# A change to a kernel

A Trainium2 kernel in raw Bass. Each change is traced through the code before it is run; then its result is given, and at the end why.

## The inputs

From the reference program:

~~~python
kernel_name = 'mk_flamingo_gated_d2_seqx_r2_f53e9f'
~~~

The reference program's inputs, by name, type and shape:

~~~text
x: float32 [8, 512, 512]
ctx_1024: float32 [8, 120, 512]
mask_BxS2_ik0: int32 [8, 120]
g_xattn: float32 [2]
g_ffn: float32 [2]
L0_xattn_W_q: float32 [512, 512]
L0_xattn_W_k: float32 [512, 512]
L0_xattn_W_v: float32 [512, 512]
L0_xattn_W_o: float32 [512, 512]
L0_ffn_Wc: float32 [512, 32, 4]
L0_ffn_bc: float32 [32, 4]
L0_ffn_W1: float32 [32, 4, 512, 32]
L0_ffn_b1: float32 [32, 4, 32]
L0_ffn_W2: float32 [32, 4, 512, 32]
L0_ffn_b2: float32 [32, 4, 512]
L1_xattn_Wq: float32 [512, 512]
L1_xattn_bq: float32 [512]
L1_xattn_Wk: float32 [512, 512]
L1_xattn_bk: float32 [512]
L1_xattn_Wv: float32 [512, 512]
L1_xattn_bv: float32 [512]
L1_xattn_Wo: float32 [512, 512]
L1_xattn_bo: float32 [512]
L1_ffn_W_r: float32 [512, 512]
L1_ffn_W_k: float32 [512, 512]
L1_ffn_W_v: float32 [512, 512]
L1_ffn_mu_r: float32 [512]
L1_ffn_mu_k: float32 [512]
~~~

## The kernel

This version passes the check below. Parts that the changes do not touch are left out, as marked.

~~~python
from collections import namedtuple
from contextlib import ExitStack
import concourse.bass as bass
import numpy as np
from concourse import mybir
ALU = mybir.AluOpType
ACT = mybir.ActivationFunctionType
AX = mybir.AxisListType
F32 = mybir.dt.float32
F32R = mybir.dt.float32r
I32 = mybir.dt.int32
P = 128
B, T, D = 8, 512, 512
S2 = 120
H, DK = 16, 32
C = D // P
NT = T // P
HJ = P // DK
ES, EF, G = 128, 32, 32
NG = B * T // G
GB = T // G
GT = P // G
# ... lines 23 to 29 left out
RING = 8
def f(ap):
    return ap.bitcast(F32)
EARLY_BYTES = 56800
# ... lines 34 to 52 left out
HALF = B // 2
# ... lines 54 to 65 left out
class Place:
    def __init__(self, nc, start, end):
        self.nc, self.here, self.end, self.at = nc, start, end, {}
    def __call__(self, name, shape, dt=F32):
        at = -(-self.here // 32) * 32
        self.here = at + 4 * int(np.prod(shape[1:]))
        assert self.here <= self.end, (name, self.here - self.end)
        self.at[name] = at
        return self.nc.alloc_sbuf_tensor_at(name, shape, dt, offset=at)
    def over(self, name, shape, other, dt=F32):
        return self.nc.alloc_sbuf_tensor_at(name, shape, dt, offset=self.at[other])
class Steps:
    def __init__(self, eng, sem, base=0):
        self.eng, self.sem, self.base, self.n = eng, sem, base, 0
# ... lines 80 to 82 left out
    def link(self, ins):
        self.count(ins)
        self.eng.wait_ge(self.sem, self.base + self.n)
class Semaphores:
    def __init__(self, nc):
        self.nc, self.held = nc, []
    def __call__(self, name):
        self.held.append(self.nc.alloc_semaphore(name=name))
# ... lines 91 to 106 left out
        last = pe.matmul(out, al, bh, start=False, stop=(c == C - 1))
    return last
def keys_and_values(nc, sb, sem, bank, ctx_t, weights, biases, mask, mask_t, x, kh_d, kl_d, v_d, norms_d, following):
    N = B * S2
    HALF = N // 2
    NB, NK, NV, NX = 4, 3, 4, 2
# ... lines 113 to 117 left out
    fill = held
# ... lines 119 to 126 left out
    full = [sem(f"kv_full{i}") for i in range(NB)]
# ... lines 128 to 135 left out
    const, ve_done, rstd_done = (sem("kv_" + s) for s in ("const", "ve_done", "rstd_done"))
# ... lines 137 to 140 left out
    KEPT, MEANS, FILLS, RENEW = {7: (0, 1), 8: (2, 3)}, {9: (0, 1), 11: (2, 3)}, {12: 0, 13: 1, 14: 2, 15: 3}, 23
# ... lines 142 to 209 left out
        steps = Steps(pool, pchain)
# ... lines 211 to 260 left out
    def vector(dve):
        steps = Steps(dve, chain)
# ... lines 263 to 278 left out
        def norm(j):
            dve.wait_ge(x_in[j % NX], 16 * (j // NX + 1))
            dve.wait_ge(const, 1)
# ... lines 282 to 295 left out
        for n, (lay, kind, u) in enumerate(units):
# ... lines 297 to 303 left out
            if kind == "k":
# ... lines 305 to 307 left out
                if lay:
                    dve.scalar_tensor_tensor(out=kl[:, k, :], in0=src[:, 0:HALF], scalar=bk[:, u // 2:u // 2 + 1],
                                             in1=f(kh[:, k, :]), op0=ALU.add, op1=ALU.subtract).then_inc(k_lo, 1)
                else:
                    dve.tensor_tensor(kl[:, k, :], src[:, 0:HALF], f(kh[:, k, :]), ALU.subtract).then_inc(k_lo, 1)
            elif lay:
# ... lines 314 to 317 left out
                dve.scalar_tensor_tensor(out=vo[:, k, 0:D], in0=src[0:S2, :], scalar=vm[:, u:u + 1],
                                         in1=bvm[:, u % 2, :], op0=ALU.mult, op1=ALU.add).then_inc(v_done, 1)
# ... lines 320 to 323 left out
            if n in MEANS:
# ... lines 325 to 327 left out
                of = slice(MEANS[n][0], MEANS[n][-1] + 1)
                steps.link(dve.tensor_tensor(mean[:, of], mean[:, of],
                                             share[:, :].unsqueeze(1).broadcast_to([P, len(MEANS[n]), B]), ALU.mult))
            if n in FILLS:
# ... lines 332 to 337 left out
                dve.tensor_tensor(craw[:, c], craw[:, c], fill[:, :], ALU.add).then_inc(filled, 1)
# ... lines 339 to 346 left out
            if n == RENEW:
                for c in range(C):
                    dve.wait_ge(new_hi, c + 1)
                    dve.tensor_tensor(cl[:, c], craw[:, c], f(ch[:, c]), ALU.subtract).then_inc(new_lo, 1)
            following.begin_dve(dve, n)
    def tensor(pe):
        for n, (lay, kind, u) in enumerate(units):
# ... lines 354 to 356 left out
            if n >= NB:
                was, of, k = units[n - NB]
                pe.wait_ge(v_done if of == "v" else k_lo, 8 * was + k + 1)
# ... lines 360 to 382 left out
class Tiles:
    def __init__(self, nc, before, rooms):
        self.nc, self.rooms, self.places = nc, rooms, {}
        self.before = {name: at for place in before for name, at in place.at.items()}
    @property
    def at(self):
        return {name: at for place in self.places.values() for name, at in place.at.items()}
    def __call__(self, name, shape, dt=F32):
        for of, (skip, size), names in self.rooms:
# ... lines 392 to 396 left out
    def over(self, name, shape, other, dt=F32):
        return self.nc.alloc_sbuf_tensor_at(name, shape, dt, offset=self.at[other])
class Uses:
    def __init__(self, before, turn, last, after=(), first=None):
        self.before, self.turn, self.last, self.after = before, turn, last, after
        self.first = turn if first is None else first
    def n(self, i, kind, k):
        known = i is None or isinstance(i, int)
        names = {None: self.before, 0: self.first, B - 1: self.last, B: self.after}.get(i, self.turn) \
            if known else self.turn
        at = [x for x, name in enumerate(names) if name == kind][k]
        if i is None:
            return at
        at += len(self.before)
        if known and i == 0:
            return at
        if known and i == B:
            return at + len(self.first) + len(self.turn) * (B - 2) + len(self.last)
        return i * len(self.turn) + (at + len(self.first) - len(self.turn))
def attention(nc, lay, io, early, late, sem, eight, after, front=None, turned_place=None):
    route, merge = lay == 0, lay == 1
    if route:
        S = Uses(["score"], ["score"] * 3 + ["bc"] + ["max"] * C + ["score"], ["score"] * 3 + ["bc"])
        V = Uses(["q"] * 2, ["pv"] * C + ["q"] * 2 + ["o"] * 2, ["pv"] * C + ["o"] * 2)
# ... lines 421 to 424 left out
    else:
        S = Uses(["score"], ["score"] * 3 + ["ln1", "bc"] + ["max"] * C + ["score"],
                 ["score"] * 3 + ["bc"])
        V = Uses(["ln1"] + ["q"] * 2, ["pv"] * C + ["q"] * 2 + ["o"] * 2, ["pv"] * C + ["o"] * 2)
        W = Uses(["merge"] * 2 + ["ln1"] + ["q"] * 2, ["merge"] * 2 + ["q"] * 2 + ["o"] * 2, ["o"] * 2)
        TB = Uses(["merge"] * 2 + ["ln1"] + ["max"] * 8 + ["mt"], ["merge"] * 2 + ["mt"], [])
    M = Uses(([] if route else ["ln1"]) + ["max"] * 8, ["sum"], ["sum"])
    XS = 3 if merge else 2
    TQ = T // 4
    WV = (("w", W), ("v", V))
    TW = (("t", TB), ("w", W))
    MT = (("m", M), ("t", TB))
    FOUR = (*TW, ("v", V), ("m", M))
    n_ = lambda s: f"a{lay}_{s}"
# ... lines 439 to 445 stand in the diff
        atl=([P, C, T], F32R), pvs=([P, C, T], F32), mt=([P, T], F32R), rs=([P, TQ], F32), rx=([P, TQ], F32R),
# ... lines 447 to 453 stand in the diff
        for n in these.split():
            shape, dt = shapes[n]
            tile[n] = place(n_(n), shape, dt)
    if route:
        allot(early, "wqh wql kl mpick kbd vals pick bc mx xr wch wcl bcol tie " + small)
        allot(late, "qh ql xth xtl woh wol pr ath atl pvs mt rs rx lg gmax perm chosen xn x")
        allot(turned_place, "mr")
    else:
        allot(early, "wqh wql xth xtl rp xn permb b2h b2l bo x qh ql pvs woh wol pr ath atl kbd kl mpick vals pick bc mx "
                     "mt rs rx sums bq " + small)
    wqh, wql, woh, wol, kl, mpick, kbd, v, pick, bc, mx, ident, mhalf, gate, part, stats, mv, mark, ve, rstd, qh, ql, \
        xth, xtl, pr, ath, atl, pvs, mt, rs, rx, xn, xs = (tile[n] for n in (
            "wqh wql woh wol kl mpick kbd vals pick bc mx ident mhalf gate part stats mv mark ve rstd qh ql xth xtl pr ath "
            "atl pvs mt rs rx xn x").split())
    raw_q, raw_o = early.over(n_("raw_q"), [P, C, D], n_("wql")), late.over(n_("raw_o"), [P, C, D], n_("wol"))
    if merge:
        xs = xs[:, :, 0:NT * D].rearrange("p x (t d) -> p x t d", d=D)
    place_of = lambda j: j % XS if route else (j + 2) % XS
    if route:
        xr, mr, wch, wcl, bcol, tie, lg, gmax, perm, chosen = (tile[n] for n in (
            "xr mr wch wcl bcol tie lg gmax perm chosen").split())
        raw_c = early.over(n_("raw_c"), [P, C, ES], n_("wcl"))
        sums = pick
# ... lines 477 to 483 stand in the diff
    full, free = {k: sem(n_("full_" + k)) for k in names}, {k: sem(n_("free_" + k)) for k in names}
    x_in, x_st = sem(n_("x_in")), sem(n_("x_st"))
    k_in, kbd_in, v_in = sem(n_("k_in")), sem(n_("kbd_in")), sem(n_("v_in"))
    w_in = [sem(n_(f"w_in{i}")) for i in range(3)]
    c_in = sem(n_("c_in"))
    w_hi, w_lo = [sem(n_(f"w_hi{i}")) for i in range(2)], [sem(n_(f"w_lo{i}")) for i in range(2)]
    const = sem(n_("const"))
    e_hi, e_lo, gated = sem(n_("e_hi")), sem(n_("e_lo")), sem(n_("gated"))
    ve_done, rstd_done = sem(n_("ve_done")), sem(n_("rstd_done"))
    xt_hi, q_hi, a_hi, a_lo = (sem(n_(s)) for s in ("xt_hi", "q_hi", "a_hi", "a_lo"))
    dchain, fchain = sem(n_("dchain")), sem(n_("fchain"))
    normed, step = sem(n_("normed")), sem(n_("step"))
    if route:
        xr_in, xn_st, perm_st, chosen_st = (sem(n_(s)) for s in ("xr_in", "xn_st", "perm_st", "chosen_st"))
        centred, scaled, xt_lo = sem(n_("centred")), sem(n_("scaled")), sem(n_("xt_lo"))
        permed, yt_hi = sem(n_("permed")), sem(n_("yt_hi"))
    else:
        bo_in = sem(n_("bo_in"))
        bo_gated, bo_added, sums_done = sem(n_("bo_gated")), sem(n_("bo_added")), sem(n_("sums_done"))
        rp_in, permb_in = [sem(n_(f"rp_in{t}")) for t in range(NT)], sem(n_("permb_in"))
    last_turn = lambda i: isinstance(i, int) and i == B - 1
    first_turn = lambda i: isinstance(i, int) and i == 0
    prior = lambda i: None if first_turn(i) else i - 1
    two_ahead = lambda i: not isinstance(i, int) or i < B - 2
    def turns(eng, turn, last=1, begin=2 if route else 1):
        for i in range(begin):
            turn(i)
        with eng.Fori(begin, B - last) as i:
            turn(i)
        for i in range(B - last, B):
            turn(i)
    rows = lambda w: w.rearrange("(c p) n -> p c n", p=P)
    tokens = lambda a: a.rearrange("(t p) d -> p t d", p=P)
    def load_x(sp, j):
        sp.dma_start(xs[:, place_of(j)], tokens(io["x"][j])).then_inc(x_in, 16)
    def load_turned(sp, j):
        sp.dma_start(xr[:, :, :], rows(io["x_t"][j])).then_inc(xr_in, 16)
        sp.dma_start(mr[:, :], io["norms"][j].rearrange("p a t -> (p a t)").partition_broadcast(P)).then_inc(xr_in, 16)
    def load_keys(sp, j):
        cols = bass.ds(j * S2, S2)
        src = io["kh"].rearrange("(c j p) s -> j p c s", p=DK, j=HJ)
        for a in range(HJ):
            sp.dma_start(f(kbd[a * DK:(a + 1) * DK, :, a * S2:(a + 1) * S2]), src[a][:, :, cols])\
              .then_inc(kbd_in, 16)
        sp.dma_start(f(kl[:, :, :]), rows(io["kl"])[:, :, cols]).then_inc(k_in, 16)
    def load_v(sp, j):
        sp.dma_start(v[:, :], io["v"][bass.ds(j * S2, S2), :]).then_inc(v_in, 16)
    def load_experts(sp, j, t):
        of = 0 if isinstance(j, int) and j < HALF else 1
        src = io["rp"][of].rearrange("u (c j a t) s d -> (u c) s j t a d", c=2, a=GT, t=NT)
        for a in range(GT):
            sp.dma_start(rp[:, t, a:a + 1], src[:, :, bass.ds(j - HALF * of, 1), t, a]).then_inc(rp_in[t], 16)
    def load_perm(sp, j):
        sp.dma_start(f(permb[:, :]), io["perm"][:, bass.ds(j * T, T)]).then_inc(permb_in, 16)
# ... lines 538 to 544 left out
    def load_weights(sp):
# ... lines 546 to 548 left out
        sp.dma_start(bcol[:, :], io["bc"].rearrange("(p a) -> p a", a=1)).then_inc(c_in, 16)
        sp.dma_start(tie[:, :], io["tie"].partition_broadcast(P)).then_inc(c_in, 16)
    def load_first(sp):
        sp.wait_ge(const, 3)
        load_turned(sp, 0)
    def load_first_keys(sp):
        load_keys(sp, 0)
        load_v(sp, 0)
# ... lines 557 to 565 stand in the diff
                                          base=0, pattern=[[-1, P]], channel_multiplier=1))
            steps.link(pool.memset(mhalf[:, :], -0.5))
            steps.link(pool.memset(mx[:, :, :, :], 0.0))
            pool.drain().then_inc(const, 1)
            steps.link(pool.memset(f(kbd[:, :, :]), 0.0))
            pool.drain().then_inc(const, 1)
            if route:
# ... lines 573 to 585 stand in the diff
                                              base=-DK * j, pattern=[[-1, C], [0, S2]], channel_multiplier=1))
# ... lines 587 to 622 stand in the diff
        for c in range(C):
            act.activation(wqh[:, c], raw_q[:, c], ACT.Copy).then_inc(w_hi[0], 1)
        if route:
            act.wait_ge(w_in[2], 16)
            act.activation(wch[:, :, :], raw_c[:, :, :], ACT.Copy).then_inc(e_hi, 1)
    def query_weights_low(dve):
        low_parts(dve, 0)
        dve.wait_ge(e_hi, 1)
        dve.tensor_tensor(wcl[:, :, :], raw_c[:, :, :], f(wch[:, :, :]), ALU.subtract).then_inc(e_lo, 1)
    def output_weights_high(act):
        act.wait_ge(w_in[1], 16)
        for c in range(C):
            act.activation(woh[:, c], raw_o[:, c], ACT.Copy).then_inc(w_hi[1], 1)
    def low_parts(eng, i):
        hi, lo, raw = ((wqh, wql, raw_q), (woh, wol, raw_o))[i]
        for c in range(C):
            eng.wait_ge(w_hi[i], c + 1)
            eng.tensor_tensor(lo[:, c], raw[:, c], f(hi[:, c]), ALU.subtract).then_inc(w_lo[i], 1)
    def first_norm(pool, j, cs):
        by_token = mr[:, :].rearrange("q (p a t) -> q a t p", a=2, t=NT)
        mean, rstd_ = by_token[:, 0], by_token[:, 1]
        of = lambda c: xr[:, c].rearrange("q (t p) -> q t p", p=P)
        for c in cs:
            pool.wait_ge(xr_in, 32 * (j + 1))
            pool.tensor_tensor(of(c), of(c), mean, ALU.subtract).then_inc(centred, 1)
        for c in cs:
            pool.wait_ge(centred, C * j + c + 1)
            pool.tensor_tensor(of(c), of(c), rstd_, ALU.mult).then_inc(scaled, 1)
    def first_norm_high(act, j, cs=range(C)):
        for c in cs:
            act.wait_ge(scaled, C * j + c + 1)
            act.activation(xth[:, c], xr[:, c], ACT.Copy).then_inc(xt_hi, 1)
    def first_norm_low(dve, j, cs=range(C)):
        for c in cs:
            dve.wait_ge(xt_hi, C * j + c + 1)
            dve.tensor_tensor(xtl[:, c], xr[:, c], f(xth[:, c]), ALU.subtract).then_inc(xt_lo, 1)
# ... lines 659 to 667 left out
    def load_behind(sp, u):
        if u == 6:
            sp.wait_ge(front.cleared, 1)
# ... lines 671 to 681 left out
        if u == HALF_U + 2:
            sp.wait_ge(const, 2)
            load_keys(sp, 0)
            sp.dma_start(bo[:, :], io["bo"].partition_broadcast(P)).then_inc(bo_in, 16)
        if u == 22:
            for k, uses in TW:
                sp.wait_ge(full[k], uses.n(None, "merge", 1) + 1)
# ... lines 689 to 700 left out
    def sync(sp):
# ... lines 702 to 709 left out
        def store_perm(i):
            sp.wait_ge(permed, i)
            sp.dma_start(io["perm"][:, bass.ds((i - 1) * T, T)], perm[:, :]).then_inc(perm_st, 16)
# ... lines 713 to 715 left out
        def turn(i):
# ... lines 717 to 724 left out
            if merge and last:
# ... lines 726 to 731 left out
                sp.wait_ge(full["v"], V.n(i, "pv", 3) + 1)
                after[0].load_weight(sp, 1)
                after[0].load_x(sp, 1)
                sp.wait_ge(full["s3"], S.n(i, "bc", 0) + 1)
# ... lines 736 to 742 left out
            if merge and ahead:
                for k, uses in TW:
                    sp.wait_ge(full[k], uses.n(i, "merge", 1) + 1)
# ... lines 746 to 748 left out
            if not last:
                for b in range(HJ):
                    sp.wait_ge(full[f"s{b}"], S.n(i, "score", 2) + 1)
# ... lines 752 to 766 left out
            if not last:
                sp.wait_ge(full["v"], V.n(i, "pv", 3) + 1)
# ... lines 769 to 776 left out
        sp.wait_ge(const, 4)
        turns(sp, turn, 2, 2)
        if route:
# ... lines 780 to 784 left out
            sp.wait_ge(full["s3"], S.n(B - 1, "bc", 0) + 1)
# ... lines 786 to 789 left out
    def gpsimd(pool):
        if merge:
# ... lines 792 to 796 left out
            pool.tensor_tensor(rstd[:, :], ve[:, :], mhalf[:, :], ALU.pow).then_inc(rstd_done, 1)
        def add_bias(j):
            for t in range(NT):
                pool.wait_ge(normed, NT * j + t + 1)
                pool.tensor_tensor(xs[:, place_of(j), t], xs[:, place_of(j), t], bo[:, :], ALU.add)\
# ... lines 802 to 810 stand in the diff
            spread_tables(pool)
            weigh_sums(0)
            pool.wait_ge(bo_gated, 1)
            add_bias(0)
        def turn(i):
            last = last_turn(i)
            if route and not first_turn(i):
                power(i - 1)
            if merge and not last:
                power(i + 1)
                add_bias(i + 1)
            if merge and last:
                for k, uses in WV:
                    pool.wait_ge(full[k], uses.n(B - 2, "q", 1) + 1)
                after[0].first_token(pool)
                after[0].power(pool, 0)
                after[0].mixes_low(pool, 0, 0)
            if merge and first_turn(i):
                low_parts(pool, 1)
            for g in range(C):
                pool.wait_ge(a_hi, C * i + g + 1)
                pool.tensor_tensor(atl[:, g], pvs[:, g], f(ath[:, g]), ALU.subtract).then_inc(a_lo, 1)
            if route and two_ahead(i):
                first_norm(pool, i + 2, range(C))
            if merge and last:
                after[0].low_parts(pool, 0)
                after[0].low_parts(pool, 1)
                after[0].mixes_low(pool, 0, 1)
            if merge and not last:
                pool.wait_ge(full["m"], M.n(i, "sum", 0) + 1)
                weigh_sums(i + 1)
# ... lines 842 to 844 left out
    def scalar(act, step_of=None):
        def turned_high(i, cs):
            for c in cs:
                k, use = turned(i, c)
                act.wait_ge(full[k], use + 1)
                act.activation(xth[:, c], bank[k][:, :], ACT.Copy).then_inc(xt_hi, 1)
        def second_norm(i, cs):
            for c in cs:
                k, uses = TW[c % 2]
                act.wait_ge(full[k], uses.n(i, "ln2", c // 2) + 1)
                act.activation(ath[:, c], bank[k][:, :], ACT.Copy).then_inc(yt_hi, 1)
        def queries(i, ms):
            for m in ms:
                k, uses = WV[m % 2]
                act.wait_ge(full[k], uses.n(i, "q", m // 2) + 1)
                act.activation(qh[:, m], bank[k][:, :], ACT.Identity,
                               bias=bq[:, m:m + 1] if merge else 0.0).then_inc(q_hi, 1)
        def negated_max(i):
            act.wait_ge(full["t"], TB.n(i, "mt", 0) + 1)
            act.activation(mt[:, :], bank["t"][:, :], ACT.Copy, scale=-1.0).then_inc(free["t"], 1)
        def choices_out(i):
# ... lines 866 to 869 left out
            act.activation(after[0].chosen[:, (B - 1) * NT:B * NT] if last else chosen[:, :, :], bank["t"][:, :].rearrange("p (t e) -> p t e", t=NT), ACT.Copy)\
# ... lines 871 to 883 left out
        def turn(i):
            last, tail = last_turn(i), route and not first_turn(i)
            def exp(h):
                g, k = h // HJ, f"s{h % HJ}"
                act.wait_ge(full[k], (S.n(i, "score", g - 1) if g else S.n(prior(i), "score", -1)) + 1)
                if g >= 2:
                    act.wait_ge(full["v"], V.n(i, "pv", g - 2) + 1)
                act.activation(pr[:, h % RING, :], bank[k][0:S2, :], ACT.Exp, scale=SCALE)\
                   .then_inc(free[k], 1)
            def values(g):
                act.wait_ge(full["v"], V.n(i, "pv", g) + 1)
                act.activation(pvs[:, g], bank["v"][:, :], ACT.Copy).then_inc(free["v"], 1)
# ... lines 896 to 900 left out
            if merge and last:
# ... lines 902 to 905 left out
            if route and first_turn(i):
# ... lines 907 to 909 left out
            if merge and last:
# ... lines 911 to 918 left out
            if merge and first_turn(i):
                output_weights_high(act)
            if merge and not last:
                turned_high(i, range(C))
            if merge and last:
                after[0].mixes_high(act, 0, 0, (2, 3))
            values(3)
            if merge and last:
                after[0].high_parts(act, 0)
            if not last:
                queries(i, (0,))
            for g in range(C):
                act.wait_ge(free[f"s{g}"], S.n(i, "bc", 0) + 1)
                if merge and first_turn(i) and not g:
                    for q in (2, 3):
                        front.written(act, q)
                act.activation(ath[:, g], pvs[:, g], ACT.Copy).then_inc(a_hi, 1)
                if not last and g == 1:
                    queries(i, (1,))
            if not last:
                queries(i, (2,))
            if tail:
                choices_out(i)
            if not last:
                queries(i, (3,))
                if route and two_ahead(i):
                    first_norm_high(act, i + 2)
                negated_max(i)
            if merge and last:
# ... lines 948 to 951 left out
        def behind(act, p):
            if p == 20:
                act.wait_ge(front.cleared, 1)
            if p == 22:
                act.wait_ge(w_in[2], 16)
                act.activation(b2h[:, :], b2[:, :], ACT.Copy).then_inc(e_hi, 1)
# ... lines 958 to 983 left out
    def vector(dve, step_of=None):
        steps = Steps(dve, dchain)
# ... lines 986 to 997 left out
        def apply(x, count, to=xn):
# ... lines 999 to 1001 left out
            for t in range(NT):
                dve.tensor_scalar(to[:, t, :], x[:, t, :], mv[:, t, 0:1], rstd[:, t:t + 1],
                                  ALU.subtract, ALU.mult).then_inc(normed, 1)
        def merged(steps, i, j, t):
# ... lines 1006 to 1008 left out
            dve.wait_ge(full[k], uses.n(i, "merge", t // 2) + 1)
            xt = xs[:, place_of(j), t]
            dve.scalar_tensor_tensor(out=xt, in0=bank[k][:, :], scalar=gate[:, 1:2], in1=xt,
                                     op0=ALU.mult, op1=ALU.add).then_inc(free[k], 1)
            dve.wait_ge(free[k], uses.n(i, "merge", t // 2) + 1)
# ... lines 1014 to 1020 left out
        def second_norm(i, cs):
            for c in cs:
                k = TW[c % 2][0]
                dve.wait_ge(yt_hi, C * (i - 1) + c + 1)
                dve.tensor_tensor(atl[:, c], bank[k][:, :], f(ath[:, c]), ALU.subtract).then_inc(free[k], 1)
# ... lines 1026 to 1042 left out
        def begin(dve, n):
            if n == 22:
                steps = Steps(dve, dchain)
                dve.wait_ge(const, 1)
# ... lines 1047 to 1059 left out
        def behind(dve, p):
            if p == 20:
                dve.wait_ge(front.cleared, 1)
            if p == 26:
                steps = Steps(dve, dchain)
                dve.wait_ge(const, 1)
# ... lines 1066 to 1069 left out
                dve.tensor_tensor(b2l[:, :], b2[:, :], f(b2h[:, :]), ALU.subtract).then_inc(e_lo, 1)
# ... lines 1071 to 1084 left out
            if p == 2 * EK - 1:
                dve.wait_ge(bo_in, 16)
                dve.tensor_scalar(bo[:, :], bo[:, :], gate[:, 0:1], None, ALU.mult).then_inc(bo_gated, 1)
# ... lines 1088 to 1090 left out
        def choose(steps, i):
# ... lines 1092 to 1101 left out
            dve.tensor_tensor(grouped(perm[:, :]), grouped(lg[:, :]),
                              gmax[:, :].unsqueeze(2).broadcast_to([P, GB, G]), ALU.is_equal)\
# ... lines 1104 to 1106 left out
        def turn(i):
            last, tail = last_turn(i), route and not first_turn(i)
            steps = Steps(dve, dchain, BEFORE if first_turn(i) else BEFORE + FIRST + TURN * (i - 1))
# ... lines 1110 to 1117 left out
            elif not last:
# ... lines 1119 to 1121 left out
                if first_turn(i):
                    for q in (2, 3):
                        front.written(dve, q)
# ... lines 1125 to 1131 left out
            dve.wait_ge(full["m"], M.n(i, "sum", 0) + 1)
            steps.link(dve.reciprocal(rs[:, :], bank["m"][:, 0:TQ]))
            steps.link(dve.tensor_copy(rx[:, :], rs[:, :]))
            dve.scalar_tensor_tensor(out=rx[:, :], in0=f(rx[:, :]), scalar=part[:, 0:1], in1=rs[:, :],
                                     op0=ALU.mult, op1=ALU.add).then_inc(free["m"], 1)
            if tail:
                choose(steps, i)
            if not last:
                queries(j, (0,))
            for g in range(C):
                k = f"s{g}"
                dve.wait_ge(full[k], S.n(i, "bc", 0) + 1)
                dve.wait_ge(free["v"], V.n(i, "pv", g) + 1)
                dve.tensor_tensor(pvs[:, g], bank[k][:, :], pvs[:, g], ALU.mult).then_inc(free[k], 1)
            if not last:
                queries(j, (1, 2))
                maxima(i, 0)
                queries(j, (3,))
                maxima(i, 1)
                maxima(i, 2)
            for t in range(NT):
                k, uses = WV[t % 2]
                dve.wait_ge(full[k], uses.n(i, "o", t // 2) + 1)
                if t == 0:
                    dve.wait_ge(x_in, 16 * (i + 1))
                    if merge:
                        dve.wait_ge(bo_added, NT * (i + 1))
                xt = xs[:, place_of(i), t]
                dve.scalar_tensor_tensor(out=xt, in0=bank[k][:, :], scalar=gate[:, 0:1], in1=xt,
                                         op0=ALU.mult, op1=ALU.add).then_inc(free[k], 1)
# ... lines 1162 to 1171 left out
        dve.wait_ge(const, 4)
# ... lines 1173 to 1181 left out
    def tensor(pe, banks_read=None, step_of=None):
# ... lines 1183 to 1234 left out
        def scores(i, j, g):
# ... lines 1236 to 1242 left out
            for n, rhs in enumerate((qh[:, g], ql[:, g], qh[:, g], mt[:, :])):
                if g == 0 and n == 3:
                    pe.wait_ge(free["t"], TB.n(i, "mt", 0) + 1)
                for b in range(HJ):
                    at = slice(b * DK, (b + 1) * DK)
# ... lines 1248 to 1251 left out
        def merge_tile(i, j, t):
# ... lines 1253 to 1255 left out
            pe.wait_ge(free[k], uses.n(i, "merge", t // 2))
# ... lines 1257 to 1259 left out
            pe.wait_ge(rp_in[t], 16 * GT * (j + 1))
# ... lines 1261 to 1265 left out
        def behind(pe, p):
            if p == 20:
                pe.wait_ge(front.cleared, 1)
# ... lines 1269 to 1280 left out
            if p in MAXIMA_AT:
                r = MAXIMA_AT.index(p)
                if r == 0:
                    pe.wait_ge(kbd_in, 16 * HJ)
# ... lines 1285 to 1288 left out
            if p == 2 * EK - 1:
                pe.wait_ge(const, 4)
                front.banks(pe)
                scores(None, 0, 0)
        def begin(pe, n):
            if n == 23:
                pe.wait_ge(w_lo[0], C)
            if n in MAXIMA_AFTER:
                if n == 24:
                    pe.wait_ge(kbd_in, 16 * HJ)
# ... lines 1299 to 1305 left out
        if route:
            pe.wait_ge(const, 4)
# ... lines 1308 to 1310 left out
        def logits(i):
            pe.wait_ge(free["t"], TB.n(i, "logits", 0))
            three_passes(pe, bank["t"][:, :], lambda c: (wch[:, c, :], wcl[:, c, :]),
                         lambda c: (ath[:, c, :], atl[:, c, :]), second_ready(i)).then_inc(full["t"], 1)
        def choices(i):
            pe.wait_ge(permed, i)
            pe.wait_ge(free["t"], TB.n(i, "chosen", 0))
            for t in range(NT):
                last = pe.transpose(bank["t"][:, t * ES:(t + 1) * ES], perm[:, t * P:(t + 1) * P], ident[:, :])
            last.then_inc(full["t"], 1)
        def turn(i):
            last_, tail = last_turn(i), route and not first_turn(i)
            merging = merge and not last_
            def values(g):
                for b in range(HJ):
                    pe.wait_ge(free[f"s{b}"], (S.n(i, "score", g - 1) if g else S.n(prior(i), "score", -1)) + 1)
                if g == 0:
                    pe.wait_ge(free["m"], M.n(i, "sum", 0))
# ... lines 1329 to 1339 stand in the diff
                pe.wait_ge(free["v"], V.n(i, "pv", g))
                for a in range(HJ):
                    h = HJ * g + a
# ... lines 1343 to 1357 stand in the diff
            scores(i, i, 1)
            values(0)
            if merge and last_:
                pe.wait_ge(free["t"], TB.n(B - 2, "mt", 0) + 1)
                pe.wait_ge(free["w"], W.n(B - 2, "o", 1) + 1)
# ... lines 1363 to 1368 left out
            if merge and last_:
# ... lines 1370 to 1376 left out
            if merging:
                first_norm(i, range(C))
            values(3)
            if tail:
                pe.wait_ge(e_lo, 1)
# ... lines 1382 to 1389 stand in the diff
            if tail:
                choices(i)
            if not last_:
                pe.wait_ge(kbd_in, 16 * HJ * (i + 2))
                for t in range(NT):
# ... lines 1395 to 1398 left out
            if first_turn(i):
                pe.wait_ge(w_lo[1], C)
            if merge and last_:
                after[0].banks_back(pe)
            for t in range(NT):
                k, uses = WV[t % 2]
                pe.wait_ge(free[k], uses.n(i, "o", t // 2))
                out, cols = bank[k][:, :], slice(t * P, (t + 1) * P)
                for m in range(C):
                    if t == 0:
                        pe.wait_ge(a_lo, C * i + m + 1)
                    pe.matmul(out, ath[:, m, cols], woh[:, m, :], start=(m == 0), stop=False)
                    pe.matmul(out, ath[:, m, cols], wol[:, m, :], start=False, stop=False)
                    ins = pe.matmul(out, atl[:, m, cols], woh[:, m, :], start=False, stop=(m == C - 1))
                    if m == C - 1:
                        ins.then_inc(full[k], 1)
                    if not last_:
                        if t < 2:
                            max_tile(i, i + 1, 2 + t, m)
# ... lines 1418 to 1422 left out
        if route:
            for g in range(C):
                pe.wait_ge(free[f"s{g}"], S.n(B - 1, "bc", 0) + 1)
            pe.wait_ge(free["m"], M.n(B - 1, "sum", 0) + 1)
            pe.wait_ge(free["v"], V.n(B - 1, "o", 1) + 1)
# ... lines 1428 to 1443 left out
    if merge:
        return Engines(sync, gpsimd, scalar, vector, tensor), banks_free, ident, mhalf, \
# ... lines 1446 to 1451 left out
def experts(nc, sb, sem, eight, io, behind):
    XQ = NTILE // 4
    WG, WE = EK // 4, 4 * EJ
    SETS, TS = NTILE // 4, 4
# ... lines 1456 to 1498 left out
        tiles = slice(q * XQ, (q + 1) * XQ - (NT if q == 3 else 0))
# ... lines 1500 to 1522 left out
    def sync(sp):
# ... lines 1524 to 1539 left out
        for u in range(EK):
# ... lines 1541 to 1544 left out
            sp.dma_start(io["rp"][2 * u // EK][u % (EK // 2)], slot(u)).then_inc(out_st[u % RO], 16)
# ... lines 1546 to 1549 left out
    def written(eng, q):
        eng.wait_ge(out_st[q], 16 * (EK // RO))
    def gathered(c, s, a):
        b, _ = use(SETS * c + s, a)
        at = GB * s + TS * a
        return gt[c % 2][:, :, at:at + TS], gbank[b][:, :].rearrange("p (t e) -> p e t", t=TS)
    def evict_act(act, c, s, banks):
        for a in banks:
# ... lines 1558 to 1560 left out
            act.activation(dst, src, ACT.Copy).then_inc(g_free[b], 1)
# ... lines 1562 to 1702 left out
def feed_forward(nc, tile, sem, eight, ident, mhalf, io):
# ... lines 1704 to 1726 left out
    bank = {k: eight[i] for k, i in BANK.items()}
    full, free = {k: sem(k + "_full") for k in BANK}, {k: sem(k + "_free") for k in BANK}
    w_in, c_in, x_in, x_st = [sem(f"f_w_in{i}") for i in range(3)], sem("f_c_in"), sem("f_x_in"), sem("f_x_st")
    w_hi, w_lo = [sem(f"f_w_hi{i}") for i in range(3)], [sem(f"f_w_lo{i}") for i in range(3)]
    const, gated = sem("f_const"), sem("f_gated")
# ... lines 1732 to 1882 left out
        steps = Steps(dve, dchain, LN_STEPS + C)
# ... lines 1884 to 1944 left out
def build(nc, a, out):
# ... lines 1946 to 1963 left out
    with ExitStack() as ctx:
        eight = [ctx.enter_context(nc.psum_tensor(f"b{i}", [P, 512], F32)) for i in range(8)]
        sem = Semaphores(nc)
        base, split, top = nc.sbuf_base, nc.sbuf_base + EARLY_BYTES, nc.sbuf_top
# ... lines 1968 to 1970 left out
        ex, begun, front = experts(nc, spaces, sem, eight, dict(
            chosen=chosen_d, xn=xn_d.rearrange("b (t p) d -> (b t) p d", p=P), w1=a["w1"], b1=a["b1"], w2=a["w2"],
            rp=rp_d), behind)
# ... lines 1974 to 1980 left out
        tiles = Tiles(nc, spaces.values(), SECOND_ROOMS)
        l1, banks_free, ident, mhalf, prologue = attention(nc, 1, second, tiles, tiles, sem, eight, later, front)
# ... lines 1983 to 2028 left out
    columns = lambda a: a.reshape(C, P).T
# ... lines 2030 to 2054 left out
~~~

## The check

Each version is built for the chip and then run in the instruction-level simulator with its race detector on. The run must end, and the outputs must be finite and agree with the reference within bounds. A version can fail by a data race, a semaphore race, a deadlock, NaN or inf, wrong values, a read of memory that it has not written, or a refusal by the build. The simulator fills memory that was never written with NaN and refuses most reads of bytes that still belong to an earlier tile.

## Change 1, to the kernel above

~~~diff
--- before.py
+++ after.py
@@ -439,7 +439,7 @@
     shapes = dict(
         wqh=([P, C, D], F32R), wql=([P, C, D], F32R), woh=([P, C, D], F32R), wol=([P, C, D], F32R),
         kl=([P, C, S2], F32R), mpick=([P, C, S2], F32R), kbd=([P, C, HJ * S2], F32R), vals=([S2, D + 1], F32),
-        pick=([S2, C, C, DK], F32), bc=([P, C, C, P], F32R), mx=([P, NT, HJ, DK], F32), ident=([P, P], F32),
+        pick=([S2, H, DK], F32), bc=([P, C, P], F32R), mx=([P, NT, HJ, DK], F32), ident=([P, P], F32),
         mhalf=([P, NT], F32), gate=([P, 2], F32), part=([P, 1], F32), stats=([P, NT, 6], F32), mv=([P, NT, 2], F32),
         mark=([P, NT + 1], F32), ve=([P, NT], F32), rstd=([P, NT], F32), qh=([P, C, T], F32R), ql=([P, C, T], F32R),
         xth=([P, C, T], F32R), xtl=([P, C, T], F32R), pr=([S2, RING, T], F32), ath=([P, C, T], F32R),
@@ -447,7 +447,7 @@
         xn=([P, NT, D], F32), x=([P, XS, NT, D] if route else [P, XS, X_SPAN // 4], F32), xr=([P, C, T], F32), mr=([P, 2 * T], F32), wch=([P, C, ES], F32R),
         wcl=([P, C, ES], F32R), bcol=([P, 1], F32), tie=([P, G], F32), lg=([P, T], F32), gmax=([P, GB], F32),
         perm=([P, T], F32), chosen=([P, NT, ES], F32), bq=([P, C], F32), bo=([P, D], F32), b2h=([ES, D], F32R),
-        b2l=([ES, D], F32R), rp=([ES, NT, GT, D], F32), permb=([ES, T], F32R), sums=([S2, C, C, DK], F32))
+        b2l=([ES, D], F32R), rp=([ES, NT, GT, D], F32), permb=([ES, T], F32R), sums=([S2, H, DK], F32))
     small = "ident mhalf gate part stats mv mark ve rstd"
     tile = {}
     def allot(place, these):
@@ -477,7 +477,8 @@
     else:
         bq, bo, b2h, b2l, rp, permb, sums = (tile[n] for n in "bq bo b2h b2l rp permb sums".split())
         b2 = early.over(n_("b2"), [ES, D], n_("b2l"))
-    blank = xr[:, :, :] if route else late.over(n_("blank"), [P, C, C * P], n_("bc"))
+    blank = xr[:, 0, :] if route else late.over(n_("blank"), [P, C * P], n_("bc"))[:, :]
+    picks = blank[:, 0:C * S2].rearrange("p (c s) -> p c s", c=C)
     xn_0 = None if route else late.over(n_("xn_0"), [P, NT, D], n_("ql"))
     names = ("s0", "s1", "s2", "s3", "v", "w", "t", "m")
     bank = dict(zip(names, eight))
@@ -557,9 +558,20 @@
     def load_second(sp):
         sp.wait_ge(xt_lo, C)
         load_turned(sp, 1)
+    def spread_rows(pool, steps, q):
+        rows_of = blank.rearrange("p (g j i) -> p g j i", g=C, j=HJ)
+        for d in range(2):
+            steps.link(pool.affine_select(out=rows_of, in_=rows_of, compare_op=ALU.not_equal, fill=1.0,
+                                          base=-DK * q - d, pattern=[[-2 * HJ, C], [-2, HJ], [0, DK]],
+                                          channel_multiplier=1))
+    def row_of_head(pool, steps):
+        steps.link(pool.memset(pick[:, :, :], 0.0))
+        for d in range(2):
+            steps.link(pool.affine_select(out=pick[:, :, :], in_=pick[:, :, :], compare_op=ALU.not_equal, fill=1.0,
+                                          base=-d, pattern=[[-2, H], [1, DK]], channel_multiplier=0))
+        pool.drain().then_inc(const, 1)
     def constants(pool, n):
         steps = Steps(pool, fchain, CONST_STEPS[n][0] if n in CONST_STEPS else 0)
-        spread = blank.rearrange("p g (q j i) -> p g q j i", q=C, j=HJ)
         if n == 0:
             steps.link(pool.memset(ident[:, :], 0.0))
             steps.link(pool.affine_select(out=ident[:, :], in_=ident[:, :], compare_op=ALU.not_equal, fill=1.0,
@@ -573,13 +585,9 @@
                 steps.link(pool.memset(blank, 0.0))
         if n in (2, 5):
             for q in range(0, 2) if n == 2 else range(2, 4):
-                for d in range(2):
-                    steps.link(pool.affine_select(out=spread[:, :, q], in_=spread[:, :, q],
-                                                  compare_op=ALU.not_equal, fill=1.0, base=-8 * q - d,
-                                                  pattern=[[-2, C], [-DK, HJ], [0, DK]], channel_multiplier=1))
+                spread_rows(pool, steps, q)
         if n == 8:
-            steps.link(pool.tensor_copy(bc[:, :, :, :], blank.rearrange("p g (q n) -> p g q n", q=C)))
-            picks = blank[:, 1, 0:C * S2].rearrange("p (c s) -> p c s", c=C)
+            steps.link(pool.tensor_copy(bc[:, :, :], blank.rearrange("p (g n) -> p g n", g=C)))
             steps.link(pool.memset(picks, 0.0))
             for j in range(HJ):
                 steps.link(pool.affine_select(out=picks, in_=picks, compare_op=ALU.not_equal, fill=1.0,
@@ -587,36 +595,22 @@
             steps.link(pool.tensor_copy(mpick[:, :, :], picks))
             pool.drain().then_inc(const, 1)
         if n == 11:
-            steps.link(pool.memset(pick[:, :, :, :], 0.0))
-            for d in range(2):
-                steps.link(pool.affine_select(out=pick[:, :, :, :], in_=pick[:, :, :, :],
-                                              compare_op=ALU.not_equal, fill=1.0, base=-d,
-                                              pattern=[[-2, C], [-8, C], [1, DK]], channel_multiplier=0))
-            pool.drain().then_inc(const, 1)
+            row_of_head(pool, steps)
         assert steps.n == (CONST_STEPS[n][1] - (merge and n == 0) if n in CONST_STEPS else 0)
     def spread_tables(pool):
         steps = Steps(pool, fchain, CONST_STEPS[0][1] - 1)
-        picks = blank[:, 1, 0:C * S2].rearrange("p (c s) -> p c s", c=C)
         steps.link(pool.memset(picks, 0.0))
         for j in range(HJ):
             steps.link(pool.affine_select(out=picks, in_=picks, compare_op=ALU.not_equal, fill=1.0, base=-DK * j,
                                           pattern=[[-1, C], [0, S2]], channel_multiplier=1))
         steps.link(pool.tensor_copy(mpick[:, :, :], picks))
-        steps.link(pool.memset(blank[:, :, :], 0.0))
-        spread = blank[:, :, :].rearrange("p g (q j i) -> p g q j i", q=C, j=HJ)
+        steps.link(pool.memset(blank, 0.0))
         for q in range(C):
-            for d in range(2):
-                steps.link(pool.affine_select(out=spread[:, :, q], in_=spread[:, :, q], compare_op=ALU.not_equal,
-                                              fill=1.0, base=-8 * q - d, pattern=[[-2, C], [-DK, HJ], [0, DK]],
-                                              channel_multiplier=1))
-        steps.link(pool.tensor_copy(bc[:, :, :, :], blank[:, :, :].rearrange("p g (q n) -> p g q n", q=C)))
+            spread_rows(pool, steps, q)
+        steps.link(pool.tensor_copy(bc[:, :, :], blank.rearrange("p (g n) -> p g n", g=C)))
         pool.drain().then_inc(const, 1)
         front.groups_read(pool, 3)
-        steps.link(pool.memset(pick[:, :, :, :], 0.0))
-        for d in range(2):
-            steps.link(pool.affine_select(out=pick[:, :, :, :], in_=pick[:, :, :, :], compare_op=ALU.not_equal, fill=1.0,
-                                          base=-d, pattern=[[-2, C], [-8, C], [1, DK]], channel_multiplier=0))
-        pool.drain().then_inc(const, 1)
+        row_of_head(pool, steps)
     CONST_STEPS = {0: (0, 6), 2: (6, 4), 5: (10, 4), 8: (14, 7), 11: (21, 3)}
     def query_weights_high(act):
         act.wait_ge(w_in[0], 16)
@@ -802,9 +796,8 @@
                     .then_inc(bo_added, 1)
         def weigh_sums(i):
             pool.wait_ge(v_in, 16 * (i + 1))
-            pool.tensor_tensor(sums[:, :, :, :].rearrange("s g q r -> s (g q r)"),
-                               pick[:, :, :, :].rearrange("s g q r -> s (g q r)"),
-                               v[:, D:D + 1].broadcast_to([S2, C * C * DK]), ALU.mult).then_inc(sums_done, 1)
+            pool.tensor_tensor(sums[:, :, :].rearrange("s h r -> s (h r)"), pick[:, :, :].rearrange("s h r -> s (h r)"),
+                               v[:, D:D + 1].broadcast_to([S2, H * DK]), ALU.mult).then_inc(sums_done, 1)
         if merge:
             power(0)
             front.groups_read(pool, 2)
@@ -1329,11 +1322,10 @@
                     pe.wait_ge(v_in, 16 * (i + 1))
                     if merge:
                         pe.wait_ge(sums_done, i + 1)
-                for q in range(C):
-                    for a in range(HJ):
-                        ins = pe.matmul(bank["m"][a * DK:(a + 1) * DK, 0:TQ], sums[:, g, q, :],
-                                        pr[:, (HJ * g + a) % RING, q * TQ:(q + 1) * TQ],
-                                        start=(g == 0 and q == 0), stop=(g == C - 1 and q == C - 1),
+                for h in range(HJ * g, HJ * (g + 1)):
+                    for q in range(C):
+                        ins = pe.matmul(bank["m"][q * DK:(q + 1) * DK, 0:TQ], sums[:, h, :],
+                                        pr[:, h % RING, q * TQ:(q + 1) * TQ], start=(h == 0), stop=(h == H - 1),
                                         skip_group_check=True)
                 if g == C - 1:
                     ins.then_inc(full["m"], 1)
@@ -1343,15 +1335,18 @@
                     ins = pe.matmul(bank["v"][a * DK:(a + 1) * DK, :], v[:, h * DK:(h + 1) * DK],
                                     pr[:, h % RING, :], start=True, stop=True)
                 ins.then_inc(full["v"], 1)
-            def spread(g):
-                k = f"s{g}"
-                pe.wait_ge(free[k], S.n(i, "bc", 0))
-                if g == 0:
-                    pe.wait_ge(free["m"], M.n(i, "sum", 0) + 1)
-                for q in range(C):
-                    ins = pe.matmul(bank[k][:, q * TQ:(q + 1) * TQ], bc[:, g, q, :], rx[:, :], start=True,
-                                    stop=True)
-                ins.then_inc(full[k], 1)
+            def spread():
+                for g in range(C):
+                    pe.wait_ge(free[f"s{g}"], S.n(i, "bc", 0))
+                pe.wait_ge(free["m"], M.n(i, "sum", 0) + 1)
+                for k in range(C):
+                    for g in range(C):
+                        q = (g + k) % C
+                        at = slice(q * DK, (q + 1) * DK)
+                        ins = pe.matmul(bank[f"s{g}"][:, q * TQ:(q + 1) * TQ], bc[at, g, :], rx[at, :], start=True,
+                                        stop=True)
+                        if k == C - 1:
+                            ins.then_inc(full[f"s{g}"], 1)
             if merging:
                 merge_tile(i, i + 1, 0)
                 merge_tile(i, i + 1, 1)
@@ -1382,8 +1377,7 @@
                 logits(i)
             if not last_:
                 queries(i, 0)
-            for g in range(C):
-                spread(g)
+            spread()
             if not last_:
                 queries(i, 1)
                 queries(i, 2)
~~~

### Trace

1. Hunks in order.
- Shapes: `pick` and `sums` go from `[S2, C, C, DK]` to `[S2, H, DK]`; `bc` goes from `[P, C, C, P]` to `[P, C, P]`.
- `blank` becomes a 2-D [128, 512] view, and `picks` is its first 480 columns.
- New helpers `spread_rows` and `row_of_head`; `constants` and `spread_tables` call them.
- `weigh_sums`: flattening only.
- `values`: the bank `m` matmuls now go to quadrant q with `sums[:, h, :]`.
- `spread`: one call, 32-row operands, banks s0..s3, waits moved to the front.
- The call site.

2. Shape sizes. `pick` was 4·4·32 = 512 floats and is 16·32 = 512, unchanged. `bc` was 2048 floats (8192 bytes) and is now 512 (2048 bytes). In layer 0's `early`, `mx xr wch wcl bcol tie` and the small tiles therefore move down 6144 bytes. Nothing grows, so space holds. Does the move place a live tile under bytes that the experts write early? Those placements (lines 34 to 52, 1968 to 1970) are left out. The printed `Place` and `Tiles` derive addresses from names and sizes, and no printed overlap depends on the old `bc` size. This stays an unseen risk.

3. `blank`. In layer 0 `xr[:, 0, :]` is [128, 512], and C·P = 512. In layer 1 it lies over `bc`, [128, 512] over [128, 512], an exact fit. `picks` takes 4·120 = 480 columns, inside 512. Could `picks` destroy the spread table, since both share columns? In `constants`, n == 8 first copies `blank` into `bc`, linked, and only then clears `picks`. In `spread_tables` the order is reversed: picks, copy to `mpick`, `memset(blank, 0.0)`, selects, copy to `bc`. Each operation is followed by the wait in `link`. In layer 1 the last copy reads and writes the same bytes element for element, and rounds them to F32R.

4. Does the load into `xr` meet the table? `load_first` waits `const` ≥ 3. The increments are: small constants 1, `kbd` 2, n == 8 gives 3, n == 11 gives 4. The third follows the linked copy out of `picks`, and `pick` itself does not use `blank`. Closed.

5. Step counts against `CONST_STEPS`.
- n = 0: `ident` memset and select, `mhalf`, `mx`, `kbd`, `blank` = 6, less one for layer 1.
- n = 2 and n = 5: two q times two d = 4.
- n = 8: copy, memset, four selects, copy = 7.
- n = 11: memset plus two selects = 3.

All match, so the assertion and the `fchain` bases 0, 6, 10, 14, 21 hold.

6. The row table. `row_of_head` fills 1 where `-d - 2h + r == 0`, so r = 2h + d. Head 0 has rows 0 and 1, head 7 rows 14 and 15, head 15 rows 30 and 31. Every one of the 32 rows has exactly one head. Only partitions 0..119 are used, through the tile's own first dimension.

7. Bank `m`. For h = 0, q = 0..3 the outputs are partitions 0..31, 32..63, 64..95, 96..127, all at columns 0:128, with `start=True`. Does one start clear another group's bits? The Trainium skill's PSUM page puts the cleared zone at bank × written quadrants, so each q clears only its own. h = 1..15 accumulate in that quadrant, and h = 15 has stop. `sums[:, h, :]` is [120, 32] and `pr[:, h % 8, q*128:(q+1)*128]` is [120, 128], a legal pair. Partition 32q + 2h + d receives the sum of head h over keys for query quarter q, plus zeros from the others. All 128 rows are filled, so `reciprocal` meets neither a stale row nor a zero row.

8. Loop position. `values(g)` takes h = 4g..4g+3; g = 0 gives 0..3, g = 2 gives 8..11 in slots 0..3, g = 3 gives 12..15 in slots 4..7. The same slots were read in the same call before, under the same waits. `ins` after the loops is h = 15, q = 3 at g = 3, the last issued, so `full["m"]` rises once. The skill states that matmuls complete in program order.

9. High and low halves. DVE forms `rx = rx*part + rs`. The old rows were 32a + 8q + 2g + d, the new ones 32q + 2h + d. The two halves are told apart by d, which is the parity of the partition in both layouts. The old layout used all 128 rows, so `part` must already have been a function of parity. No change is needed there.

10. The spread table. `spread_rows` selects p − 32q − d − 8g − 2j = 0, so p = 32q + 2(4g + j) + d. Examples: q = 0, g = 0, j = 0 gives 0 and 1; q = 2, g = 1, j = 3 gives 78 and 79; q = 3, g = 3, j = 3 gives 126 and 127. Column block j has 32 columns, matching `pvs` partitions 32j..32j+31 for head 4g + j. The product over rows `at` gives high plus low of that head's reciprocal for quarter q. Both operands start at 32q, are F32R, and have shapes [32, 128] and [32, 128]. The output is 128 partitions by 128 columns. Values are right.

11. Do the row tiles collide in PSUM? The order is k = 0: (s0,q0), (s1,q1), (s2,q2), (s3,q3); k = 1: (s0,q1), (s1,q2), (s2,q3), (s3,q0); k = 3: (s0,q3), (s1,q0), (s2,q1), (s3,q2). Four neighbours use four different banks and four different row tiles. Bank s0 is next written by row tile 1, which was occupied by (s1,q1), issued after (s0,q0). Starts and ends are monotone in program order, so the second stream into s0 follows (s1,q1), whose end is not before that of (s0,q0). At the seam k = 0 to 1 for s3, row tile 0 was freed by (s0,q0), but (s3,q0) must still follow (s2,q3), which reuses row tile 3 after (s3,q3). In-order start closes it. The skill warns that different row tiles may not access one bank at once; a checker that demanded a semaphore there, regardless of time, could still object.

12. Semaphores and deadlock. All four `free[s_g]` waits now precede the first matmul. The uses before `bc` are released by score evictions on ACT and, in layer 1, by the first norm; ACT performs its exponentials before waiting for `bc` to be freed. None depends on an earlier `spread` matmul. The wait on `free["m"]` remains. Each `full["s_g"]` rises once, at k = 3, after the other three writes to that bank. Four `start=True` writes have disjoint columns, and clearing bits leaves data intact.

13. `weigh_sums` multiplies 512 flat elements with `v[:, D:D+1]`, under the same `v_in` wait and later `full["m"]` wait. No new race.

14. The algebra, counts and waits agree. The riskiest new access is a second row tile writing a bank s_g, closed by the diagonal order together with in-order matmul starts and ends. The moved tiles remain the unseen risk. The expectation is a run that finishes with matching outputs.

Verdict before the run: it passes the check (chance of passing: 73 in 100).

### Result

The version failed with a data race.

~~~text
PsumBankConflict: PSUM bank conflict (core 0): PE WRITE(b0) and the earlier PE WRITE(b0) both use PSUM bank 0, partitions 0-31, and nothing orders them: the earlier instruction is PE instruction #609 and engine PE is only synchronized with PE instructions through #592. PSUM collision: two Tensor Engine matmuls from different row tiles (stationary operands at SBUF partitions 0 and 32, tiling mode 32x128) write the same PSUM bank quadrant (partitions 0-127 and 0-127) without ordering. The PE array runs different row tiles of one tiling mode concurrently; on trn2 this is NRT error 1004 (PSUM_COLLISION) at 4 or more fp32 columns per matmul and silently wrong sums at 1-2 columns.
Prior Instruction I-6265 :  PE Matmult wait:S[a0_free_m]>=9 out=[dt.float32@b0_set:[[512, 128], [1, 128]]] in=[dt.float32r@a0_rx_92_set:[[128, 32], [1, 128]], dt.float32r@a0_bc_64_set:[[512, 32], [1, 128]]] start_tensor_calc=True stop_tensor_calc=True tile_size=(32, 128) tile_position=(0, 0) 
Current Instruction I-6269 :  PE Matmult out=[dt.float32@b0_set+128:[[512, 128], [1, 128]]] in=[dt.float32r@a0_rx_92_set+4096:[[128, 32], [1, 128]], dt.float32r@a0_bc_64_set+16384:[[512, 32], [1, 128]]] start_tensor_calc=True stop_tensor_calc=True tile_size=(32, 128) tile_position=(32, 0) 
~~~

## Why change 1 failed

Another version passed the same check. Against the failing version (the hunks that bear on the fault; one other is left out):

~~~diff
--- before.py
+++ after.py
@@ -820,9 +821,9 @@
                 after[0].mixes_low(pool, 0, 0)
             if merge and first_turn(i):
                 low_parts(pool, 1)
-            for g in range(C):
-                pool.wait_ge(a_hi, C * i + g + 1)
-                pool.tensor_tensor(atl[:, g], pvs[:, g], f(ath[:, g]), ALU.subtract).then_inc(a_lo, 1)
+            for q in range(C):
+                pool.wait_ge(a_hi, C * i + q + 1)
+                pool.tensor_tensor(quarter(atl, q), quarter(pvs, q), f(quarter(ath, q)), ALU.subtract).then_inc(a_lo, 1)
             if route and two_ahead(i):
                 first_norm(pool, i + 2, range(C))
             if merge and last:
@@ -920,13 +921,13 @@
                 after[0].high_parts(act, 0)
             if not last:
                 queries(i, (0,))
-            for g in range(C):
-                act.wait_ge(free[f"s{g}"], S.n(i, "bc", 0) + 1)
-                if merge and first_turn(i) and not g:
-                    for q in (2, 3):
-                        front.written(act, q)
-                act.activation(ath[:, g], pvs[:, g], ACT.Copy).then_inc(a_hi, 1)
-                if not last and g == 1:
+            if merge and first_turn(i):
+                for of in (2, 3):
+                    front.written(act, of)
+            for q in range(C):
+                act.wait_ge(free[f"s{q}"], S.n(i, "bc", 0) + 1)
+                act.activation(quarter(ath, q), quarter(pvs, q), ACT.Copy).then_inc(a_hi, 1)
+                if not last and q == 1:
                     queries(i, (1,))
             if not last:
                 queries(i, (2,))
@@ -1131,11 +1132,12 @@
                 choose(steps, i)
             if not last:
                 queries(j, (0,))
-            for g in range(C):
-                k = f"s{g}"
+            dve.wait_ge(free["v"], V.n(i, "pv", C - 1) + 1)
+            for q in range(C):
+                k, part_of = f"s{q}", quarter(pvs, q)
                 dve.wait_ge(full[k], S.n(i, "bc", 0) + 1)
-                dve.wait_ge(free["v"], V.n(i, "pv", g) + 1)
-                dve.tensor_tensor(pvs[:, g], bank[k][:, :], pvs[:, g], ALU.mult).then_inc(free[k], 1)
+                dve.tensor_tensor(part_of, bank[k][:, :].rearrange("p (g n) -> p g n", g=C), part_of, ALU.mult)\
+                   .then_inc(free[k], 1)
             if not last:
                 queries(j, (1, 2))
                 maxima(i, 0)
@@ -1339,14 +1341,13 @@
                 for g in range(C):
                     pe.wait_ge(free[f"s{g}"], S.n(i, "bc", 0))
                 pe.wait_ge(free["m"], M.n(i, "sum", 0) + 1)
-                for k in range(C):
-                    for g in range(C):
-                        q = (g + k) % C
+                for g in range(C):
+                    for q in range(C):
                         at = slice(q * DK, (q + 1) * DK)
-                        ins = pe.matmul(bank[f"s{g}"][:, q * TQ:(q + 1) * TQ], bc[at, g, :], rx[at, :], start=True,
+                        ins = pe.matmul(bank[f"s{q}"][:, g * TQ:(g + 1) * TQ], bc[at, g, :], rx[at, :], start=True,
                                         stop=True)
-                        if k == C - 1:
-                            ins.then_inc(full[f"s{g}"], 1)
+                        if g == C - 1:
+                            ins.then_inc(full[f"s{q}"], 1)
             if merging:
                 merge_tile(i, i + 1, 0)
                 merge_tile(i, i + 1, 1)
@@ -1398,9 +1399,8 @@
                 k, uses = WV[t % 2]
                 pe.wait_ge(free[k], uses.n(i, "o", t // 2))
                 out, cols = bank[k][:, :], slice(t * P, (t + 1) * P)
+                pe.wait_ge(a_lo, C * i + t + 1)
                 for m in range(C):
-                    if t == 0:
-                        pe.wait_ge(a_lo, C * i + m + 1)
                     pe.matmul(out, ath[:, m, cols], woh[:, m, :], start=(m == 0), stop=False)
                     pe.matmul(out, ath[:, m, cols], wol[:, m, :], start=False, stop=False)
                     ins = pe.matmul(out, atl[:, m, cols], woh[:, m, :], start=False, stop=(m == C - 1))
~~~

`spread()` writes bank `s0` from all four row tiles. With `q = (g + k) % C`, the order is (s0,q0), (s1,q1), (s2,q2), (s3,q3), then (s0,q1). The operands `bc[at, g, :]` and `rx[at, :]` start at SBUF partition 32q, so q selects the row tile.

I-6265 reads `rx` at offset 0 and writes `b0_set`. I-6269, four ids later, reads `rx+4096` (32 rows × 128) and `bc+16384` (32 × 512), and writes `b0_set+128`. All 128 output partitions, hence all four quadrants, are shared, though the columns are disjoint. No semaphore wait separates the two.

The deciding rule is in the message and the Trainium skill's PSUM page: different row tiles of one tiling mode may not write one bank quadrant unordered. The passing kernel used full-height `bc[:, g, q, :]`, a single row tile, so queue order sufficed.

The repair writes `bank[f"s{q}"][:, g * TQ:(g + 1) * TQ]`, so in `spread()` each bank has one row tile. That cures the hazard; the Pool, ACT, DVE and output-matmul edits follow because a bank now holds a quarter of the tokens for all groups.

A chip would likely be harmed: the skill measured error 1004 at 4 or more fp32 columns, and these have 128.

The trace in hindsight. Step 11 went wrong. It listed the exact pair, (s0,q0) and (s0,q1), then concluded "In-order start closes it". It assumed that monotone starts and ends keep (s0,q1) out of the bank until (s0,q0) has finished writing. The skill's tensor page says that starts and ends come in program order; for different row tiles that order alone does not keep one matmul's writes from overlapping the next one's. It also describes different row tiles running concurrently, starts about 4 ns apart, and one matmul's drain overlapping the next one's fill. Its PSUM page quotes that software must synchronize different row tiles on one bank.

The step even noted that "a checker that demanded a semaphore there" could object, and step 14 still treated the diagonal order as closing the matter. The printed `spread()` has no wait inside its k and g loops, which decides it.

Recounted, these numbers hold: `bc` shrinks by 6144 bytes, the step counts match `CONST_STEPS`, and rows 32q + 2h + d agree between `row_of_head` and `spread_rows`. Bank `m` uses column tiles in separate quadrants, so step 7 stands.

To carry over. When a matmul is cut into 32-row operands, list for each PSUM bank quadrant the start partitions of the operands that write it; if two row tiles of one tiling mode share it, put a wait or an explicit drain between them or give each row tile its own bank, since issue order on the queue does not keep their writes from overlapping in time.
